# A change to a kernel

A Trainium2 kernel in raw Bass. Each change is traced through the code before it is run; then its result is given, and at the end why.

## The inputs

From the reference program:

~~~python
kernel_name = 'mk_prb_d1_jaxref_r8_62d4ed'
~~~

The reference program's inputs, by name, type and shape:

~~~text
L0_attn_x: float32 [8, 256, 128]
L0_attn_Wg: float32 [128, 128]
L0_attn_bg: float32 [128]
L0_attn_Wv: float32 [128, 128]
L0_attn_bv: float32 [128]
L0_attn_Wo: float32 [128, 128]
L0_attn_bo: float32 [128]
L0_ffn_Wg: float32 [128, 32]
L0_ffn_W1: float32 [32, 128, 64]
L0_ffn_W2: float32 [32, 64, 128]
L0_ffn_W3: float32 [32, 128, 64]
L0_ffn_Ws1: float32 [128, 128]
L0_ffn_Ws2: float32 [128, 128]
L0_ffn_Ws3: float32 [128, 128]
~~~

## The kernel

This version passes the check below. Parts that the changes do not touch are left out, as marked.

~~~python
import numpy as np
import concourse.bass as bass
from concourse import mybir
from contextlib import ExitStack
P = 128
def windowed_attention_and_routed_experts(nc, tokens_in, project_in, bias_in, out_bias_in, attn_out_in,
                                          up_in, down_in, tokens_out):
    f32, f32r, bf16 = mybir.dt.float32, mybir.dt.float32r, mybir.dt.bfloat16
    ALU = mybir.AluOpType
    ACT = mybir.ActivationFunctionType
    AX = mybir.AxisListType
    TILES = tokens_in.shape[1]
    D = tokens_in.shape[2]
    HEADS, HD = 16, 8
    SEQ_TILES = 2
    BANDS = SEQ_TILES + 1
    EXPERTS = 32
    TOP = 4
    PAIRS = up_in.shape[1]
    CHUNK_TILES = 4
    CHUNK = CHUNK_TILES * P
    CHUNKS = TILES // CHUNK_TILES
    SEQS = CHUNK_TILES // SEQ_TILES
    QUAD = 4
    GROUPS = SEQS * HEADS // QUAD
    CHUNK_HEADS = GROUPS * QUAD
    GPS = GROUPS // SEQS
    COL_TILE = 32
    QUADS = HEADS // QUAD
    OCTETS = GROUPS // 2
# ... lines 31 to 33 left out
    SEQ = SEQ_TILES * P
    LN_EPS, CORR_EPS = 1e-5, 1e-8
    G_RING, L_RING, T_RING = 4, 2, 4
    PROJ = project_in.shape[1]
    GL = D + EXPERTS
    ctx = ExitStack()
    with ctx:
# ... lines 41 to 55 left out
        up_hi = sb("up_hi", [P, PAIRS, 2, P], f32r)
        up_lo = sb("up_lo", [P, PAIRS, 2, P], f32r)
        STAGE = 1280
        up_stage = sb("up_stage", [P, 2, STAGE])
        down_hi = sb("down_hi", [P, PAIRS, D], f32r)
        down_lo = sb("down_lo", [P, PAIRS, D], f32r)
# ... lines 62 to 69 left out
        gates = outcome[:, :, :].rearrange("p a (t e) -> p (a t) e", e=EXPERTS)
        logits = gates
        ident = sb("ident", [P, P])
# ... lines 73 to 78 left out
        turned = y_sb
# ... lines 80 to 91 left out
        damp = [sb(f"damp{i}", [P, BANDS, P]) for i in range(T_RING)]
# ... lines 93 to 95 left out
        plain = [sb(f"plain{s}", [P, SEQ_TILES, HEADS, HD + 1]) for s in range(SEQS)]
# ... lines 97 to 105 left out
        stage_flat = up_stage[:, :, :].rearrange("p i a -> p (i a)")
        gate_row = [stage_flat[:, i * CHUNK:(i + 1) * CHUNK] for i in range(G_RING)]
        silu = xT[:, 0:CHUNK]
        hidden = [xT[:, (i + 1) * CHUNK:(i + 2) * CHUNK] for i in range(3)]
        hidden_slot = [k % 3 for k in range(PAIRS)]
        def early(buf, rows, cols, at=0):
# ... lines 112 to 131 left out
        with ExitStack() as early_ctx:
            xn, genes = (early_ctx.enter_context(nc.sbuf_tensor(name, [P, TILES, D], f32)) for name in ("xn", "genes"))
        hidden_lo += [sb(f"hidden_lo{i}", [P, CHUNK], f32r) for i in range(1, 3)]
        hidden_hi = [sb(f"hidden_hi{i}", [P, CHUNK], f32r) for i in range(3)]
        mixed = stage_flat[:, G_RING * CHUNK:(G_RING + 1) * CHUNK].rearrange("p (a b) -> p a b", a=2)
        squares = xn
        def flat(buf):
            return buf.rearrange({3: "p a b -> p (a b)", 4: "p a b c -> p (a b c)"}[len(buf.shape)])
        stage_c, stage_r, stage_d, stage_p = flat(corr2[1][:, :, :]), flat(row_log[1][:, :, :, :]), flat(
# ... lines 141 to 154 stand in the diff
        fresh_row = y_sb[:, 0:512].rearrange("p (t e) -> p t e", e=EXPERTS)
        H1, H3, Y, S0, S1, U, TA, TB = (pb(n) for n in ("H1", "H3", "Y", "S0", "S1", "U", "TA", "TB"))
        S = [S0, S1]
        XT = [S0, U, TA, TB]
        GENE_BANKS = [H1, H3]
        PARTS = [slice(0, CHUNK_TILES), slice(CHUNK_TILES, TILES)]
        gates_dram = nc.dram_tensor("gates_dram", (EXPERTS, TILES * P), f32, kind="Internal").ap()
        logs_dram = nc.dram_tensor("logs_dram", (TILES, HEADS, P), f32, kind="Internal").ap()
        planes_dram = nc.dram_tensor("planes_dram", (CHUNKS, 2, P, CHUNK), f32, kind="Internal").ap()
# ... lines 164 to 206 stand in the diff
        for kind, (first, count) in first_time.items():
            spacing = TURN / count * (0.93 if kind in pair_kinds else 1)
# ... lines 209 to 215 stand in the diff
                assert at < SLOTS_AHEAD + TURN, (kind, k)
# ... lines 217 to 275 stand in the diff
            ahead = todo[i][2]
            for kind, k, other in todo[i - 1::-1] if i else ():
                if kind in TB_KINDS:
                    return kind, k + (other - ahead) * TB_KINDS[kind]
            if todo is head:
                return None
            kind, k, other = [step for step in steps if step[0] in TB_KINDS][-1]
            return kind, k + (other - 1 - ahead) * TB_KINDS[kind]
# ... lines 284 to 290 stand in the diff
        xn_shift, squared, spread, bias_turned, out_bias = (sem(n) for n in (
            "xn_shift", "squared", "spread", "bias_turned", "out_bias"))
        piece_high, piece_low = sem("piece_high"), sem("piece_low")
        made = sem("made")
# ... lines 295 to 299 left out
        projected, genes_kept, valued, values_kept = (sem(n) for n in (
# ... lines 301 to 303 left out
        unit_ready, unit_turned, unit_high_kept, unit_low_kept = (sem(n) for n in (
# ... lines 305 to 308 left out
        shifted, prob_ready, chosen_ready, counted, gates_ready = (sem(n) for n in (
# ... lines 310 to 313 left out
        gates_turned, gates_kept, logs_turned, logs_kept = (sem(n) for n in (
            "gates_turned", "gates_kept", "logs_turned", "logs_kept"))
        gates_stored = [sem(f"gates_stored{i}") for i in range(2)]
# ... lines 317 to 342 left out
        def _(sp):
# ... lines 344 to 348 left out
            sp.dma_start(gene_b0[:, :], bias_in[0:D].partition_broadcast(P)).then_inc(proj_in, 16)
# ... lines 350 to 352 left out
            for i, (_, _, source, stage) in enumerate(pieces):
                sp.dma_start(stage, source).then_inc(w_in[i], 16)
                if i == 3:
                    sp.dma_start(value_b[:, :], bias_in[D:2 * D].rearrange("(p o) -> p o", o=1)).then_inc(consts_in, 16)
                    sp.dma_start(wo_b[:, :], out_bias_in.partition_broadcast(P)).then_inc(consts_in, 16)
                    sp.dma_start(wo[:, :], attn_out_in).then_inc(wo_in, 16)
            logs_rows = logs_dram.rearrange("t h p -> (t h) p")
            def logs_store(first, rows, at, part):
                sp.dma_start(logs_rows[first:first + rows, :], turned_log[0:rows, at, :]).then_inc(logs_stored[part], 16)
            def log_rows(c, g):
                s, q = g // GPS, g % GPS
# ... lines 364 to 369 stand in the diff
                sp.dma_start(planes_dram[q].rearrange("w r t -> r w t"),
                             planes[q % 2][:, :, :].bitcast(f32)).then_inc(plane_stored[q % 2], 16)
            def kq_load(c, s):
                sp.wait_ge(scored.sem, scored.after(c, (s + 1) * GPS * 2 - 1 - CHUNK_HEADS // 2))
                high, low = (planes_dram[bass.ds(c, 1), w, :, s * SEQ:(s + 1) * SEQ].rearrange(
                    "o (q r) t -> r (o q) t", q=QUADS) for w in range(2))
                for which, terms in ((0, (high, high, low)), (1, (high, low, high))):
                    rows = key_query[s][:, which, :, :].bitcast(f32)
                    for j, src in enumerate(terms):
                        sp.dma_start(rows[j + 1::4, :, :], src).then_inc(kq_ld[s], 16)
            def run(turn, todo):
                for i, (kind, k, ahead) in enumerate(todo):
# ... lines 382 to 384 left out
                    if kind == "rest_store":
                        sp.wait_ge(logs_kept, 2)
                        logs_store(64, P, 1, 1)
                        logs_store(64 + P, 64, 0, 1)
                    if kind == "kq_load":
                        if todo is head:
                            sp.wait_ge(cleared, 2)
                        kq_load(c, 1)
                    if kind == "kq_next" and todo is not last_turn:
                        kq_load(c + 1, 0)
                    if kind == "log_rows":
# ... lines 396 to 411 stand in the diff
                        for half in range(2):
                            row = gates_dram[2 * (k - 1) + half, bass.ds(c * CHUNK, CHUNK)]
                            sp.dma_start(gate_row[slot][half * 64:(half + 1) * 64, :],
                                         row.partition_broadcast(64)).then_inc(gate_ld[slot], 16)
                    if kind == "store":
                        sp.wait_ge(summed.sem, summed.after(c, 0))
                        sp.dma_start(tokens_out[:, bass.ds(c * CHUNK_TILES, CHUNK_TILES), :],
                                     x[:, bass.ds(c * CHUNK_TILES, CHUNK_TILES), :]).then_inc(stored, 16)
            sp.wait_ge(logs_kept, 1)
            logs_store(0, 64, 0, 0)
            plane_store(0)
            sp.wait_ge(logs_stored[0], 16)
            log_rows(0, 0)
            sp.wait_ge(plane_stored[0], 16)
            sp.wait_ge(cleared, 1)
# ... lines 427 to 432 stand in the diff
            for i in range(2):
                sp.wait_ge(plane_stored[i], 16 * CHUNKS // 2)
            with sp.Fori(0, CHUNKS - 1) as turn:
                run(turn, steps)
            run(CHUNKS - 1, last_turn)
            sp.wait_ge(stored, 16 * CHUNKS)
        @block.gpsimd
        def _(pool):
# ... lines 441 to 473 left out
            for s in range(SEQS):
# ... lines 475 to 479 left out
            def piece_rest(i):
# ... lines 481 to 491 stand in the diff
                pool.sem_inc(let_on, 1)
            def run(turn, todo):
                for i, (kind, k, ahead) in enumerate(todo):
                    c = turn + ahead if ahead else turn
                    if kind == "piece_rest":
                        piece_rest(k)
                    if kind == "clear":
                        pool.wait_ge(gates_ready, 2)
                        nc.gpsimd.memset(key_query[1][:, :, :, :].bitcast(f32), 0.0).then_inc(cleared, 1)
                    if kind == "build":
                        s = k
                        rows = bass.ds(c * CHUNK_TILES + s * SEQ_TILES, SEQ_TILES)
                        pool.wait_ge(tb_written["plain"].sem, tb_written["plain"].after(c, k - SEQS))
                        pool.wait_ge(mix_done.sem, mix_done.after(c, (s + 1) * GPS - 1 - GROUPS))
                        pool.wait_ge(damped.sem, damped.after(c, (s + 1) * GPS * QUAD - 1 - CHUNK_HEADS))
# ... lines 507 to 527 left out
                    if kind == "gate" and k >= 1:
                        slot = (k - 1) % G_RING
                        uses = (PAIRS - 1) // G_RING
                        pool.wait_ge(glu_done.sem, glu_done.after(c, k))
                        pool.wait_ge(gate_ld[slot], c * (32 * uses) + 32 * ((k - 1) // G_RING + 1))
# ... lines 533 to 538 stand in the diff
            run(CHUNKS - 1, last_turn)
        @block.scalar
        def _(act):
            for count in (damped, squared2, silu_done, high_done, y_kept):
                act.sem_inc(count.sem, count.per)
            def root(part):
                r = PARTS[part]
# ... lines 546 to 557 left out
            def square_genes(q):
                act.wait_ge(genes_kept, (q + 1) * CHUNK_TILES // 2)
                r = slice(q * CHUNK_TILES, (q + 1) * CHUNK_TILES)
                nc.scalar.activation(squares[:, r, :], genes[:, r, :], ACT.Square).then_inc(squared, 1)
# ... lines 562 to 565 left out
            def split(i):
                high, _, _, stage = pieces[i]
                act.wait_ge(w_in[i], 16)
                nc.scalar.activation(high, stage, ACT.Copy).then_inc(piece_high, 1)
            def unit_high(q):
# ... lines 571 to 573 left out
                bank = Y if q == 0 else TA
                nc.scalar.activation(planes[q % 2][:, 0, :], bank[:, :], ACT.Copy).then_inc(unit_high_kept, 1)
            def gene_roots(part):
                r = PARTS[part]
                act.wait_ge(norm2_ready, (1, CHUNKS)[part])
                nc.scalar.activation(norm[:, r, :], norm2[:, r, :], ACT.Sqrt).then_inc(norm_ready, 1)
            def gene_logs(part):
                r = PARTS[part]
                act.wait_ge(clamped, part + 1)
# ... lines 583 to 588 stand in the diff
                nc.scalar.activation(prob[:, r], shifted_logits[:, r], ACT.Exp).then_inc(prob_ready, 1)
# ... lines 590 to 599 left out
            unit_high(0)
            odd_rows(3)
            act.wait_ge(logs_turned, 1)
            nc.scalar.activation(turned_log[0:64, 0, :], S1[0:64, 0:P], ACT.Copy).then_inc(logs_kept, 1)
# ... lines 604 to 626 stand in the diff
                    if kind == "damp":
                        g, h = k // QUAD, k % QUAD
                        s = g // GPS
                        if h == 0:
                            act.wait_ge(log_ld[g % L_RING], c * (16 * GROUPS // L_RING) + 16 * (g // L_RING + 1))
                            act.wait_ge(built.sem, built.after(c, s))
                        act.wait_ge(correlated.sem, correlated.after(c, k - T_RING))
                        at = (g % GPS) * QUAD + h
                        rows = row_log[g % L_RING]
                        nc.scalar.activation(damp[k % T_RING][:, 0:2, :], rows[:, :, h, :], ACT.Tanh,
                                             bias=key_log[s][:, 0, at:at + 1])
                        nc.scalar.activation(damp[k % T_RING][:, 2, :], rows[:, 1, h, :], ACT.Tanh,
# ... lines 639 to 646 stand in the diff
                        act.wait_ge(logs_turned, 2)
                        act.wait_ge(logs_stored[0], 16)
# ... lines 649 to 658 stand in the diff
                            act.wait_ge(norm2_ready, CHUNKS)
# ... lines 660 to 663 left out
                        nc.scalar.activation(hidden_hi[slot][:, :], hidden[slot][:, :],
# ... lines 665 to 671 stand in the diff
                        nc.scalar.activation(corr2[g % 2][:, h, :], corr[g % 2][:, h, :], ACT.Square,
                                             scale=0.5).then_inc(squared2.sem, 1)
                    if kind == "plain_keep":
                        if k == 1 and todo is head:
                            act.wait_ge(logs_stored[0], 16)
                            act.wait_ge(logs_stored[1], 32)
                        act.wait_ge(tb_written["plain"].sem, tb_written["plain"].after(c, k))
                        act.wait_ge(norm_step.sem, norm_step.after(c, NORM_STEPS * (k + 1) - 1 - NORM_STEPS * SEQS))
                        nc.scalar.activation(plain[k][:, :, :, :].rearrange("p a b c -> p (a b c)"),
                                             TB[:, 0:SEQ_TILES * HEADS * (HD + 1)],
                                             ACT.Copy).then_inc(tb_read["plain"].sem, 1)
                    if kind == "silu":
                        act.wait_ge(up1_done.sem, up1_done.after(c, k))
                        act.wait_ge(glu_done.sem, glu_done.after(c, k - 1))
                        nc.scalar.activation(silu, H1[:, :], ACT.Silu).then_inc(silu_done.sem, 1)
                    if kind == "attend_keep":
                        act.wait_ge(tb_written["attend"].sem, tb_written["attend"].after(c, k))
                        nc.scalar.activation(attended_T[:, :], TB[:, 0:SEQ], ACT.Copy).then_inc(tb_read["attend"].sem, 1)
                    if kind == "y_keep":
                        act.wait_ge(down_done.sem, down_done.after(c, PAIRS - 1))
                        act.wait_ge(tb_written["finish"].sem, tb_written["finish"].after(c, -1))
# ... lines 693 to 700 left out
        def _(dve):
# ... lines 702 to 709 left out
            def token_stats(part):
                r = PARTS[part]
                tiles = range(r.start, r.stop)
                for t in tiles:
                    if t % CHUNK_TILES == 0:
                        dve.wait_ge(x_in[t // CHUNK_TILES], 16)
                    last = nc.vector.bn_stats(stats[:, t, :], x[:, t, :])
# ... lines 717 to 751 left out
            def sum_squares(q):
                r = slice(q * CHUNK_TILES, (q + 1) * CHUNK_TILES)
                dve.wait_ge(squared, q + 1)
                nc.vector.tensor_reduce(norm2[:, r, :], squares[:, r, :].rearrange("p t (h d) -> p t h d", d=HD),
                                        AX.X, ALU.add).then_inc(norm2_ready, 1)
# ... lines 757 to 781 left out
            def route_top(part):
                r = PARTS[part]
                here, count = slice(0, r.stop - r.start), r.stop - r.start
                for t in range(r.start, r.stop):
                    last = nc.vector.max(top8[:, t, :], logits[:, t, :])
                chain(last)
                chain(nc.vector.tensor_tensor(shifted_logits[:, here], logits[:, r, :],
                                              top8[:, r, 0:1].to_broadcast([P, count, EXPERTS]), ALU.subtract))
                nc.vector.tensor_tensor(per_tile[0][:, r], top8[:, r, TOP - 1], top8[:, r, 0],
                                        ALU.subtract).then_inc(fourth_ready, 1)
                if part:
                    dve.wait_ge(prob_ready, 1)
                nc.vector.tensor_scalar(shifted_logits[:, here], shifted_logits[:, here], -87.33, None,
                                        ALU.max).then_inc(shifted, 1)
                dve.wait_ge(fourth_ready, part + 1)
                chain(nc.vector.tensor_scalar(per_tile[0][:, r], per_tile[0][:, r], -87.33, None, ALU.max))
                dve.wait_ge(shifted, part + 1)
# ... lines 799 to 816 left out
            def route_weigh(part):
                r = PARTS[part]
                here, count = slice(0, r.stop - r.start), r.stop - r.start
                dve.wait_ge(prob_ready, part + 1)
                nc.vector.tensor_reduce(per_tile[2][:, r], prob[:, here], AX.X, ALU.add).then_inc(summed_prob, 1)
                dve.wait_ge(chosen_ready, part + 1)
                chain(nc.vector.tensor_tensor(spare[:, here], prob[:, here], chosen[:, r, :], ALU.mult))
                dve.wait_ge(summed_prob, part + 1)
                chain(nc.vector.reciprocal(per_tile[2][:, r], per_tile[2][:, r]))
                share = per_tile[2][:, r].unsqueeze(2).to_broadcast([P, count, EXPERTS])
                chain(nc.vector.tensor_tensor(spare[:, here], spare[:, here], share, ALU.mult))
            def route_gates(part):
                r = PARTS[part]
                here, count = slice(0, r.stop - r.start), r.stop - r.start
                dve.wait_ge(counted, part + 1)
                bank = (Y, TA)[part]
                place = bank[:, 0:count * EXPERTS].rearrange("p (t e) -> p t e", e=EXPERTS)
                nc.vector.scalar_tensor_tensor(out=gates[:, r, :], in0=place, scalar=float(CAPACITY),
                                               in1=spare[:, here], op0=ALU.is_le, op1=ALU.mult).then_inc(gates_ready, 1)
# ... lines 836 to 848 left out
            unit_low(0)
            dve.wait_ge(made, 5)
            route_top(0)
            route_ties(0)
# ... lines 853 to 868 stand in the diff
                    if kind == "unit_genes":
                        unit_genes(k + 1)
                    if kind == "unit_low":
                        unit_low(k + 1)
# ... lines 873 to 880 stand in the diff
                        route_choose(1)
                    if kind == "route_d":
                        route_weigh(1)
                    if kind == "route_e":
                        route_gates(1)
                    if kind == "low":
# ... lines 887 to 894 left out
                    if kind == "correlate":
                        g, h = k // QUAD, k % QUAD
                        dve.wait_ge(scored.sem, scored.after(c, k // 2))
# ... lines 898 to 904 stand in the diff
                            op1=ALU.mult).then_inc(correlated.sem, 1)
# ... lines 906 to 912 stand in the diff
                        dve.wait_ge(mix_turned.sem, mix_turned.after(c, k))
                        s, half = k // 2, k % 2
                        src = TA[:, :].rearrange("p (a h w) -> p a h w", h=8, w=16)[:, :, :, 0:HD + 1]
                        dst = sums[s][:, :, :, 8 * half:8 * half + 8, :].rearrange("p a b h w -> p (a b) h w")
                        nc.vector.tensor_copy(dst, src).then_inc(sums_kept.sem, 1)
                    if kind == "glu":
# ... lines 919 to 933 left out
                        dve.wait_ge(tb_written["fit"].sem, tb_written["fit"].after(c, k))
                        nc.vector.reciprocal(total[:, :], TB[:, 0:HEADS]).then_inc(tb_read["fit"].sem, 1)
                        dve.wait_ge(tb_read["fit"].sem, tb_read["fit"].after(c, k))
# ... lines 937 to 956 left out
                        dve.wait_ge(tb_read["plain"].sem, tb_read["plain"].after(c, k))
# ... lines 958 to 962 left out
                        dve.wait_ge(tb_written["attend"].sem, tb_written["attend"].after(c, k - 1))
# ... lines 964 to 971 left out
                        dve.wait_ge(tb_written["add_attended"].sem, tb_written["add_attended"].after(c, k))
# ... lines 973 to 975 left out
                                                x[:, r, :], ALU.add).then_inc(tb_read["add_attended"].sem, 1)
                    if kind == "finish_keep":
                        dve.wait_ge(tb_written["finish"].sem, tb_written["finish"].after(c, 0))
                        dve.wait_ge(tb_read["add_attended"].sem, tb_read["add_attended"].after(c, SEQS - 1))
# ... lines 980 to 983 left out
                        dve.sem_inc(tb_read["finish"].sem, 1)
# ... lines 985 to 990 left out
        def _(pe):
# ... lines 992 to 994 left out
            def turn_tokens(q):
                pe.wait_ge(xn_even, (q + 1) * CHUNK_TILES // 2)
                pe.wait_ge(xn_odd, (q + 1) * CHUNK_TILES // 2)
                for j in range(CHUNK_TILES):
                    last = nc.tensor.transpose(XT[q][:, j * P:(j + 1) * P], xn[:, q * CHUNK_TILES + j, :], ident[:, :])
                last.then_inc(xT_turned, 1)
            def project_genes(q):
                pe.wait_ge(xT_kept, q + 1)
                for i in range(q * CHUNK_TILES // 2, (q + 1) * CHUNK_TILES // 2):
                    if i >= 2:
                        pe.wait_ge(genes_kept, i - 1)
                    for j in range(2):
                        t = 2 * i + j
                        last = nc.tensor.matmul(GENE_BANKS[i % 2][:, j * GL:(j + 1) * GL], xT[:, t * P:(t + 1) * P],
                                                gene_w[:, :], start=True, stop=True, skip_group_check=True)
                    last.then_inc(projected, 1)
            def project_values(q):
                if q == 0:
                    pe.wait_ge(x_lo_kept, 1)
                elif q == 1:
                    pe.wait_ge(logs_kept, 1)
                else:
                    pe.wait_ge(values_kept, q - 1)
                for j in range(CHUNK_TILES):
                    t = q * CHUNK_TILES + j
                    last = nc.tensor.matmul(S[q % 2][:, j * P:(j + 1) * P], xT[:, t * P:(t + 1) * P],
                                            proj_w[:, GL:PROJ], start=True, stop=True, skip_group_check=True)
                last.then_inc(valued, 1)
            def turn_unit(q):
                pe.wait_ge(unit_ready, q + 1)
                bank = Y if q == 0 else TA
                for j in range(CHUNK_TILES):
                    last = nc.tensor.transpose(bank[:, j * P:(j + 1) * P], unit[:, q * CHUNK_TILES + j, :], ident[:, :])
                last.then_inc(unit_turned, 1)
            def count_places(part):
                r = PARTS[part]
                bank, width = (Y, TA)[part], (r.stop - r.start) * EXPERTS
                by_place = chosen.rearrange("p t e -> p (t e)")
                last = nc.tensor.matmul(bank[:, 0:width], upto_b[:, :], by_place[:, r.start * EXPERTS:r.stop * EXPERTS],
                                        start=True, stop=False, skip_group_check=True)
                for back in range(1, r.stop):
                    first = max(r.start, back)
                    last = nc.tensor.matmul(bank[:, (first - r.start) * EXPERTS:width], ones_b[:, :],
# ... lines 1038 to 1043 stand in the diff
                    "p t h -> p (t h)"), ident[:, :])
            turn_tokens(0)
            pe.wait_ge(ordered, 5)
            project_genes(0)
            turn_unit(0)
            pe.wait_ge(half_ready, 1)
# ... lines 1050 to 1067 stand in the diff
                    def take_tb():
                        before = use_before(todo, i)
# ... lines 1070 to 1072 left out
                    def take_ta():
                        kind, k = ta_before(todo, i) or (None, 0)
                        if kind == "unit_turn":
                            pe.wait_ge(unit_low_kept, k + 2)
                        if kind == "rest_turn":
                            pe.wait_ge(logs_kept, 2)
                        if kind == "count_rest":
                            pe.wait_ge(gates_ready, 2)
                        if kind == "gates_turn":
                            pe.wait_ge(gates_kept, 2)
                        if kind == "mix_turn":
                            pe.wait_ge(sums_kept.sem, sums_kept.after(c, k))
# ... lines 1085 to 1102 stand in the diff
                        count_places(1)
                    if kind == "unit_turn":
                        take_ta()
                        turn_unit(k + 1)
                    if kind == "rest_turn":
# ... lines 1108 to 1110 left out
                        turn_logs(TA[:, P:2 * P], range(3 * CHUNK_TILES, TILES)).then_inc(logs_turned, 1)
                    if kind == "score":
                        s, q = k // (2 * GPS), k % (2 * GPS) // 2
                        if k == 0 and todo is head:
                            pe.wait_ge(values_kept, CHUNKS)
# ... lines 1116 to 1122 left out
                        for i in range(2):
                            last = nc.tensor.matmul(S[i][:, SEQ:SEQ + P], keys[i][:, P:SEQ], queries[i][:, P:SEQ],
                                                    start=True, stop=True)
                        last.then_inc(scored.sem, 1)
                    if kind in ("mix_corr", "mix_square"):
# ... lines 1128 to 1138 left out
                        for t in range(SEQ_TILES):
                            for h in range(QUAD):
                                cols = slice(power * SEQ + t * P, power * SEQ + SEQ)
                                rhs = src[:, h, 0:SEQ] if t == 0 else src[:, h, SEQ:SEQ + P]
                                pair = v32[s][:, t, QUAD * half + h, 16 * side:16 * side + COL_TILE]
                                last = nc.tensor.matmul(U[h * COL_TILE:(h + 1) * COL_TILE, cols], pair, rhs,
# ... lines 1145 to 1170 left out
                                         skip_group_check=True).then_inc(tb_written["plain"].sem, 1)
# ... lines 1172 to 1176 left out
                                         stop=True).then_inc(tb_written["fit"].sem, 1)
# ... lines 1178 to 1182 left out
                        last.then_inc(tb_written["attend"].sem, 1)
                    if kind == "add_attended":
                        pe.wait_ge(tb_read["attend"].sem, tb_read["attend"].after(c, k))
# ... lines 1186 to 1189 left out
                        last.then_inc(tb_written["add_attended"].sem, 1)
# ... lines 1191 to 1227 left out
                        last.then_inc(tb_written["finish"].sem, 1)
# ... lines 1229 to 1237 left out
def kernel(L0_attn_x, L0_attn_Wg, L0_attn_bg, L0_attn_Wv, L0_attn_bv, L0_attn_Wo, L0_attn_bo, L0_ffn_Wg,
# ... lines 1239 to 1241 left out
    B, T, D = L0_attn_x.shape
    E, _, H = L0_ffn_W1.shape
# ... lines 1244 to 1265 left out
~~~

## The check

Each version is built for the chip and then run in the instruction-level simulator with its race detector on. The run must end, and the outputs must be finite and agree with the reference within bounds. A version can fail by a data race, a semaphore race, a deadlock, NaN or inf, wrong values, a read of memory that it has not written, or a refusal by the build. The simulator fills memory that was never written with NaN and refuses most reads of bytes that still belong to an earlier tile.

## Change 1, to the kernel above

~~~diff
--- before.py
+++ after.py
@@ -141,14 +141,14 @@
             corr[1][:, :, :]), flat(planes[1][:, :, :].bitcast(f32))
         pieces = [(high[:, a:b], low[:, a:b], source[:, a:b], stage) for high, low, source, a, b, stage in (
             (up_hi, up_lo, up_in, 16, 17, stage_r[:, 0:256]), (down_hi, down_lo, down_in, 16, 17, stage_r[:, 256:384]),
+            (up_hi, up_lo, up_in, 6, 9, stage_flat[:, 0:768]), (up_hi, up_lo, up_in, 9, 12, stage_flat[:, 768:1536]),
+            (up_hi, up_lo, up_in, 12, 16, stage_flat[:, 1536:2560]),
             (up_hi, up_lo, up_in, 0, 3, stage_c[:, 0:768]), (up_hi, up_lo, up_in, 3, 6, stage_c[:, 768:1536]),
             (down_hi, down_lo, down_in, 0, 4, stage_d[:, 0:512]), (down_hi, down_lo, down_in, 4, 8, stage_d[:, 512:1024]),
-            (up_hi, up_lo, up_in, 6, 9, stage_flat[:, 0:768]), (up_hi, up_lo, up_in, 9, 12, stage_flat[:, 768:1536]),
-            (up_hi, up_lo, up_in, 12, 16, stage_flat[:, 1536:2560]), (down_hi, down_lo, down_in, 8, 12, stage_p[:, 0:512]),
-            (down_hi, down_lo, down_in, 12, 16, stage_p[:, 512:1024]))]
+            (down_hi, down_lo, down_in, 8, 12, stage_p[:, 0:512]), (down_hi, down_lo, down_in, 12, 16, stage_p[:, 512:1024]))]
         pieces = [(flat(high), flat(low), flat(source), stage) for high, low, source, stage in pieces]
-        UP_PIECES = {0: range(16, 17), 2: range(0, 3), 3: range(3, 6), 6: range(6, 9), 7: range(9, 12), 8: range(12, 16)}
-        DOWN_PIECES = {1: range(16, 17), 4: range(0, 4), 5: range(4, 8), 9: range(8, 12), 10: range(12, 16)}
+        UP_PIECES = {0: range(16, 17), 2: range(6, 9), 3: range(9, 12), 4: range(12, 16), 5: range(0, 3), 6: range(3, 6)}
+        DOWN_PIECES = {1: range(16, 17), 7: range(0, 4), 8: range(4, 8), 9: range(8, 12), 10: range(12, 16)}
         up_piece, down_piece = ([next(i for i, pairs in table.items() if k in pairs) for k in range(PAIRS)]
                                 for table in (UP_PIECES, DOWN_PIECES))
         unit = genes
@@ -164,43 +164,43 @@
         TURN = CHUNK_HEADS // 2
         SLOTS_AHEAD = 8
         first_time = {
-            "score": (2.46, CHUNK_HEADS // 2),
-            "mix_corr": (5.45, GROUPS),
-            "mix_square": (5.45, GROUPS),
-            "mix_turn": (7.81, OCTETS),
-            "up1": (3.25, PAIRS),
-            "up3": (3.80, PAIRS),
-            "down": (8.14, PAIRS),
-            "plain": (2.17, SEQS),
-            "fit": (12.82, SEQS),
-            "attend": (14.14, SEQS),
-            "add_attended": (14.46, SEQS),
-            "finish": (23.57, 1),
-            "damp": (-0.24, CHUNK_HEADS),
-            "square": (1.62, CHUNK_HEADS),
-            "silu": (1.86, PAIRS),
-            "high": (4.04, PAIRS),
-            "plain_keep": (0.82, SEQS),
-            "attend_keep": (12.32, SEQS),
-            "y_keep": (20.90, 1),
-            "build": (-4.00, SEQS),
-            "correlate": (0.95, CHUNK_HEADS),
-            "mix_keep": (5.79, OCTETS),
-            "sum_keep": (6.62, OCTETS),
-            "glu": (2.21, PAIRS),
-            "low": (4.81, PAIRS),
-            "denominator": (10.68, SEQS),
-            "weigh": (11.23, SEQS),
-            "add_keep": (13.41, SEQS),
-            "finish_keep": (22.81, 1),
-            "window": (4.20, CHUNK_HEADS),
-            "gate": (7.10, PAIRS),
-            "bias": (11.88, 1),
-            "kq_next": (9.24, 1),
-            "kq_load": (2.01, 1),
-            "log_rows": (-4.00, GROUPS),
-            "gate_rows": (0.21, PAIRS),
-            "store": (22.26, 1),
+            "score": (0.31, CHUNK_HEADS // 2),
+            "mix_corr": (3.27, GROUPS),
+            "mix_square": (3.27, GROUPS),
+            "mix_turn": (6.26, OCTETS),
+            "up1": (1.56, PAIRS),
+            "up3": (2.03, PAIRS),
+            "down": (5.57, PAIRS),
+            "plain": (2.19, SEQS),
+            "fit": (11.07, SEQS),
+            "attend": (12.06, SEQS),
+            "add_attended": (12.42, SEQS),
+            "finish": (21.66, 1),
+            "damp": (1.09, CHUNK_HEADS),
+            "square": (2.63, CHUNK_HEADS),
+            "silu": (3.43, PAIRS),
+            "high": (5.08, PAIRS),
+            "plain_keep": (4.45, SEQS),
+            "attend_keep": (13.65, SEQS),
+            "y_keep": (21.80, 1),
+            "build": (2.37, SEQS),
+            "correlate": (1.92, CHUNK_HEADS),
+            "mix_keep": (6.77, OCTETS),
+            "sum_keep": (7.81, OCTETS),
+            "glu": (3.57, PAIRS),
+            "low": (5.54, PAIRS),
+            "denominator": (12.31, SEQS),
+            "weigh": (12.76, SEQS),
+            "add_keep": (14.60, SEQS),
+            "finish_keep": (23.77, 1),
+            "window": (2.91, CHUNK_HEADS),
+            "gate": (5.75, PAIRS),
+            "bias": (8.95, 1),
+            "kq_next": (8.89, 1),
+            "kq_load": (0.31, 1),
+            "log_rows": (-3.14, GROUPS),
+            "gate_rows": (0.37, PAIRS),
+            "store": (21.09, 1),
         }
         pair_kinds = ("up1", "up3", "silu", "glu", "gate", "high", "low", "down", "gate_rows")
         timed = []
@@ -209,7 +209,7 @@
             for k in range(count):
                 at = first + k * spacing
                 if kind == "build" and k == 1:
-                    at = 11.44
+                    at = 7.68
                 if kind == "correlate":
                     at = first + k // 2 + 0.1 * (k % 2)
                 at = max(at, 0)
@@ -217,59 +217,52 @@
                 timed.append((at, kind, k))
         timed.sort(key=lambda step: (step[0] - SLOTS_AHEAD) % TURN)
         steps = [(kind, k, 1 if at < SLOTS_AHEAD else 0) for at, kind, k in timed]
+        head_first = {
+        }
         head_only = [
-            (0.00, ("gates_keep", 0, 1)),
-            (0.00, ("split", 4, 1)),
-            (0.00, ("route_a", 0, 1)),
-            (0.17, ("split", 5, 1)),
-            (0.17, ("rest_keep", 0, 1)),
-            (0.19, ("route_b", 0, 1)),
-            (0.24, ("gates_turn", 0, 1)),
-            (0.27, ("route_c", 0, 1)),
-            (0.29, ("piece_rest", 4, 1)),
-            (0.34, ("piece_rest", 5, 1)),
-            (0.38, ("split", 6, 1)),
-            (0.40, ("split", 7, 1)),
-            (0.57, ("split", 8, 1)),
-            (0.73, ("out_bias", 0, 1)),
-            (0.75, ("gates_store", 0, 1)),
-            (0.95, ("rest_turn", 0, 1)),
-            (0.98, ("route_d", 0, 1)),
-            (1.23, ("expose", 0, 1)),
-            (1.40, ("split", 9, 1)),
-            (1.41, ("piece_rest", 6, 1)),
-            (1.48, ("count_rest", 0, 1)),
-            (1.64, ("plane_store", 0, 1)),
-            (1.65, ("split", 10, 1)),
-            (1.72, ("piece_rest", 7, 1)),
-            (1.78, ("route_e", 0, 1)),
-            (1.94, ("unit_genes", 0, 1)),
-            (2.01, ("gates_store", 1, 1)),
-            (2.47, ("gates_keep", 1, 1)),
-            (2.66, ("unit_high", 0, 1)),
-            (2.69, ("unit_low", 0, 1)),
-            (3.50, ("piece_rest", 8, 1)),
-            (3.74, ("unit_genes", 1, 1)),
-            (3.80, ("kq_load", 0, 1)),
-            (3.94, ("gates_turn", 1, 1)),
-            (4.28, ("unit_high", 1, 1)),
-            (4.31, ("unit_genes", 2, 1)),
-            (4.36, ("unit_low", 1, 1)),
-            (4.38, ("unit_turn", 0, 1)),
-            (4.64, ("rest_store", 0, 1)),
-            (4.69, ("piece_rest", 9, 1)),
-            (5.06, ("unit_high", 2, 1)),
-            (5.28, ("unit_low", 2, 1)),
-            (5.56, ("unit_turn", 1, 1)),
-            (5.63, ("piece_rest", 10, 1)),
-            (6.84, ("plane_store", 1, 1)),
-            (7.14, ("unit_turn", 2, 1)),
-            (7.92, ("plane_store", 2, 1)),
-            (7.99, ("clear", 0, 1)),
+            (0.00, ("out_bias", 0, 1)),
+            (0.01, ("split", 7, 1)),
+            (0.02, ("split", 8, 1)),
+            (0.03, ("split", 9, 1)),
+            (0.04, ("split", 10, 1)),
+            (0.50, ("rest_turn", 0, 1)),
+            (0.55, ("rest_keep", 0, 1)),
+            (0.60, ("rest_store", 0, 1)),
+            (0.70, ("piece_rest", 5, 1)),
+            (0.90, ("piece_rest", 6, 1)),
+            (1.10, ("piece_rest", 7, 1)),
+            (1.30, ("piece_rest", 8, 1)),
+            (1.50, ("piece_rest", 9, 1)),
+            (1.80, ("piece_rest", 10, 1)),
+            (0.30, ("route_b", 0, 1)),
+            (1.30, ("route_c", 0, 1)),
+            (2.00, ("count_rest", 0, 1)),
+            (2.10, ("route_d", 0, 1)),
+            (2.60, ("route_e", 0, 1)),
+            (2.80, ("gates_turn", 0, 1)),
+            (2.90, ("gates_keep", 0, 1)),
+            (3.00, ("gates_store", 0, 1)),
+            (3.10, ("clear", 0, 1)),
+            (3.30, ("kq_load", 0, 1)),
+            (3.50, ("unit_genes", 0, 1)),
+            (3.90, ("unit_turn", 0, 1)),
+            (4.10, ("unit_high", 0, 1)),
+            (4.30, ("unit_low", 0, 1)),
+            (4.50, ("plane_store", 0, 1)),
+            (5.00, ("unit_genes", 1, 1)),
+            (5.40, ("unit_turn", 1, 1)),
+            (5.60, ("unit_high", 1, 1)),
+            (5.80, ("unit_low", 1, 1)),
+            (6.00, ("plane_store", 1, 1)),
+            (6.50, ("unit_genes", 2, 1)),
+            (6.90, ("unit_turn", 2, 1)),
+            (7.10, ("unit_high", 2, 1)),
+            (7.30, ("unit_low", 2, 1)),
+            (7.50, ("plane_store", 2, 1)),
         ]
-        head = [step for at, step in sorted(
-            [(at, (kind, k, 1)) for at, kind, k in timed if at < SLOTS_AHEAD and kind != "kq_load"] + head_only,
-            key=lambda step: step[0])]
+        head = [(at - first_time[kind][0] + head_first.get(kind, first_time[kind][0]), (kind, k, 1))
+                for at, kind, k in timed if at < SLOTS_AHEAD and kind != "kq_load"]
+        head = [step for at, step in sorted(head + head_only, key=lambda step: step[0])]
         last_turn = [step for step in steps if step[2] == 0]
         TB_KINDS = {"plain": SEQS, "fit": SEQS, "attend": SEQS, "add_attended": SEQS, "finish": 1}
         def use_before(todo, i):
@@ -284,7 +277,7 @@
         TA_KINDS = ("unit_turn", "rest_turn", "count_rest", "gates_turn", "mix_turn")
         def ta_before(todo, i):
             return next(((kind, k) for kind, k, _ in (todo[i - 1::-1] if i else ())
-                         if kind in TA_KINDS and (kind, k) != ("gates_turn", 0)), None)
+                         if kind in TA_KINDS), None)
         x_in = [sem(f"x_in{i}") for i in range(CHUNKS)]
         proj_in, consts_in, wo_in = sem("proj_in"), sem("consts_in"), sem("wo_in")
         w_in = [sem(f"w_in{i}") for i in range(len(pieces))]
@@ -364,6 +357,14 @@
                 sp.wait_ge(damped.sem, damped.after(c, QUAD * (g - L_RING) + QUAD - 1))
                 src = logs_dram[bass.ds(c * CHUNK_TILES + s * SEQ_TILES, SEQ_TILES), q * QUAD:(q + 1) * QUAD, :]
                 sp.dma_start(row_log[g % L_RING][:, :, :, :], src.partition_broadcast(P)).then_inc(log_ld[g % L_RING], 16)
+            def gates_store(part):
+                sp.wait_ge(gates_kept, part + 1)
+                chunks = slice(0, 1) if part == 0 else slice(1, CHUNKS)
+                by_quarter = gates_dram.rearrange("e (c b p) -> b e c p", b=4, p=P)
+                by_chunk = turned.rearrange("r (c p) -> r c p", p=P)
+                for b in range(4):
+                    sp.dma_start(by_quarter[b][:, chunks], by_chunk[b * EXPERTS:(b + 1) * EXPERTS, chunks]).then_inc(
+                        gates_stored[part], 16)
             def plane_store(q):
                 sp.wait_ge(unit_high_kept, q + 1)
                 sp.wait_ge(unit_low_kept, q + 1)
@@ -396,16 +397,7 @@
                         if not (todo is head and k < L_RING):
                             log_rows(c, k)
                     if kind == "gates_store":
-                        sp.wait_ge(gates_kept, k + 1)
-                        part = slice(0, 1) if k == 0 else slice(1, CHUNKS)
-                        by_quarter = gates_dram.rearrange("e (c b p) -> b e c p", b=4, p=P)
-                        by_chunk = turned.rearrange("r (c p) -> r c p", p=P)
-                        for b in range(4):
-                            sp.dma_start(by_quarter[b][:, part], by_chunk[b * EXPERTS:(b + 1) * EXPERTS, part]).then_inc(
-                                gates_stored[k], 16)
-                        if k == 0:
-                            sp.wait_ge(gates_stored[0], 16 * 4)
-                            sp.wait_ge(piece_low, 9)
+                        gates_store(1)
                     if kind == "gate_rows" and k >= 1:
                         slot = (k - 1) % G_RING
                         sp.wait_ge(gated_done.sem, gated_done.after(c, k - 1 - G_RING))
@@ -427,6 +419,9 @@
             kq_load(0, 0)
             sp.wait_ge(piece_low, 2)
             log_rows(0, 1)
+            gates_store(0)
+            sp.wait_ge(gates_stored[0], 16 * 4)
+            sp.wait_ge(piece_low, 5)
             run(-1, head)
             sp.wait_ge(logs_stored[1], 32)
             sp.wait_ge(gates_stored[1], 16 * 4)
@@ -481,11 +476,13 @@
                 high, low, _, stage = pieces[i]
                 pool.wait_ge(piece_high, i + 1)
                 nc.gpsimd.tensor_tensor(low, stage, high.bitcast(f32), ALU.subtract).then_inc(piece_low, 1)
-            pool.wait_ge(unit_ready, 1)
-            for i in range(4):
+            for i in range(2):
+                piece_rest(i)
+            pool.wait_ge(chosen_ready, 1)
+            for i in range(2, 5):
                 piece_rest(i)
             pool.wait_ge(filled, n[0])
-            pool.wait_ge(values_kept, CHUNKS)
+            pool.wait_ge(values_kept, 1)
             pool.wait_ge(half_ready, 1)
             outside = pool.to_reg(-1.0)
             def go():
@@ -533,6 +530,7 @@
                         nc.gpsimd.tensor_tensor(hidden[hidden_slot[k]], hidden[hidden_slot[k]],
                                                 gate_row[slot][:, :], ALU.mult).then_inc(gated_done.sem, 1)
             run(-1, head)
+            pool.wait_ge(values_kept, CHUNKS)
             pool.wait_ge(half_ready, 2)
             with pool.Fori(0, CHUNKS - 1) as turn:
                 run(turn, steps)
@@ -583,6 +581,10 @@
                 nc.scalar.activation(norm[:, r, :], norm[:, r, :], ACT.Ln, scale=CORR_EPS ** -0.5).then_inc(logged, 1)
                 act.wait_ge(logged, part + 1)
                 nc.scalar.activation(half_log[:, r, :], norm[:, r, :], ACT.Copy, scale=0.5).then_inc(half_ready, 1)
+            def gates_keep(part):
+                act.wait_ge(gates_turned, part + 1)
+                bank, cols = ((Y, slice(0, P)), (TA, slice(P, CHUNKS * P)))[part]
+                nc.scalar.activation(turned[:, cols], bank[:, 0:cols.stop - cols.start], ACT.Copy).then_inc(gates_kept, 1)
             def expose(part):
                 r = slice(0, PARTS[part].stop - PARTS[part].start)
                 act.wait_ge(shifted, part + 1)
@@ -604,23 +606,28 @@
             keep_tokens(1)
             keep_tokens(2)
             keep_tokens(3)
+            expose(0)
             keep_high(1)
             split(0)
             split(1)
             square_genes(1)
             keep_high(2)
+            split(2)
             keep_values(0)
             square_genes(2)
             keep_high(3)
+            split(3)
+            square_genes(3)
+            gates_keep(0)
+            split(4)
             keep_values(1)
-            square_genes(3)
-            split(2)
+            gene_roots(1)
             keep_values(2)
-            gene_roots(1)
-            split(3)
+            split(5)
             keep_values(3)
             gene_logs(1)
-            expose(0)
+            expose(1)
+            split(6)
             def run(turn, todo):
                 for i, (kind, k, ahead) in enumerate(todo):
                     c = turn + ahead if ahead else turn
@@ -639,8 +646,6 @@
                                              bias=key_log[s][:, 1, at:at + 1]).then_inc(damped.sem, 1)
                     if kind == "unit_high":
                         unit_high(k + 1)
-                    if kind == "expose":
-                        expose(1)
                     if kind == "split":
                         split(k)
                     if kind == "rest_keep":
@@ -649,10 +654,7 @@
                         nc.scalar.activation(turned_log[:, 1, :], TA[:, 0:P], ACT.Copy)
                         nc.scalar.activation(turned_log[0:64, 0, :], TA[0:64, P:2 * P], ACT.Copy).then_inc(logs_kept, 1)
                     if kind == "gates_keep":
-                        act.wait_ge(gates_turned, k + 1)
-                        bank, cols = ((Y, slice(0, P)), (TA, slice(P, CHUNKS * P)))[k]
-                        nc.scalar.activation(turned[:, cols], bank[:, 0:cols.stop - cols.start],
-                                             ACT.Copy).then_inc(gates_kept, 1)
+                        gates_keep(1)
                     if kind == "high":
                         if k == 0 and todo is head:
                             act.wait_ge(unit_turned, 1)
@@ -665,7 +667,7 @@
                                              ACT.Copy).then_inc(high_done.sem, 1)
                     if kind == "square":
                         if k == QUAD and todo is head:
-                            act.wait_ge(piece_low, 4)
+                            act.wait_ge(piece_low, 7)
                         g, h = k // QUAD, k % QUAD
                         act.wait_ge(correlated.sem, correlated.after(c, k))
                         act.wait_ge(mix_done.sem, mix_done.after(c, g - 2))
@@ -853,16 +855,17 @@
             keep_genes(1)
             route_choose(0)
             keep_genes(2)
+            route_weigh(0)
+            sum_squares(1)
+            route_gates(0)
             keep_low(1)
             keep_genes(3)
-            sum_squares(1)
             keep_low(2)
             sum_squares(2)
+            sum_squares(3)
             keep_low(3)
-            sum_squares(3)
+            route_top(1)
             gene_norms(1)
-            route_weigh(0)
-            route_gates(0)
             def run(turn, todo):
                 for i, (kind, k, ahead) in enumerate(todo):
                     c = turn + ahead if ahead else turn
@@ -873,8 +876,6 @@
                     if kind == "out_bias":
                         dve.wait_ge(bias_turned, 1)
                         nc.vector.tensor_tensor(wo_b[:, :], H1[:, 0:D], wo_b[:, :], ALU.add).then_inc(out_bias, 1)
-                    if kind == "route_a":
-                        route_top(1)
                     if kind == "route_b":
                         route_ties(1)
                     if kind == "route_c":
@@ -898,7 +899,7 @@
                         dve.wait_ge(windowed.sem, windowed.after(c, k))
                         dve.wait_ge(mix_done.sem, mix_done.after(c, g - 2))
                         if k == QUAD and todo is head:
-                            dve.wait_ge(piece_low, 6)
+                            dve.wait_ge(piece_low, 9)
                         nc.vector.scalar_tensor_tensor(
                             out=corr[g % 2][:, h, :], in0=damp[k % T_RING][:, :, :].rearrange("p a b -> p (a b)"),
                             scalar=1.0, in1=S[k % 2][:, 0:BANDS * P], op0=ALU.add,
@@ -906,7 +907,7 @@
                     if kind == "mix_keep":
                         dve.wait_ge(mix_done.sem, mix_done.after(c, 2 * k + 1))
                         if k == 0 and todo is head:
-                            dve.wait_ge(piece_low, 9)
+                            dve.wait_ge(piece_low, 5)
                         dve.wait_ge(mix_turned.sem, mix_turned.after(c, k - 1))
                         nc.vector.tensor_copy(mixed.rearrange("p a b -> p (a b)"), U[:, :]).then_inc(mix_kept.sem, 1)
                     if kind == "sum_keep":
@@ -1038,6 +1039,14 @@
                                             by_place[:, (first - back) * EXPERTS:(r.stop - back) * EXPERTS],
                                             start=False, stop=back == r.stop - 1, skip_group_check=True)
                 last.then_inc(counted, 1)
+            def turn_gates(part):
+                pe.wait_ge(gates_ready, part + 1)
+                for j in range(PARTS[part].start // CHUNK_TILES, PARTS[part].stop // CHUNK_TILES):
+                    at = (j - part) * P
+                    last = nc.tensor.transpose(
+                        (Y, TA)[part][:, at:at + P],
+                        gates[:, CHUNK_TILES * j:CHUNK_TILES * (j + 1), :].rearrange("p t e -> p (t e)"), ident[:, :])
+                last.then_inc(gates_turned, 1)
             def turn_logs(out, tiles):
                 width = len(tiles) * HEADS
                 return nc.tensor.transpose(out[0:width, :], half_log[:, tiles.start:tiles.stop, :].rearrange(
@@ -1050,18 +1059,21 @@
             turn_logs(S1[:, 0:P], range(0, CHUNK_TILES)).then_inc(logs_turned, 1)
             for q in range(1, CHUNKS):
                 turn_tokens(q)
+            project_genes(1)
+            project_values(0)
+            project_genes(2)
+            pe.wait_ge(made, 5)
+            pe.wait_ge(unit_low_kept, 1)
+            pe.wait_ge(chosen_ready, 1)
+            count_places(0)
+            project_genes(3)
+            turn_gates(0)
             for q in range(1, CHUNKS):
-                project_genes(q)
-            for q in range(CHUNKS):
                 project_values(q)
             pe.wait_ge(genes_kept, TILES // 2)
             pe.wait_ge(spread, 1)
             pe.wait_ge(wo_in, 16)
             nc.tensor.matmul(H1[:, 0:D], value_bb[:, :], wo[:, :], start=True, stop=True).then_inc(bias_turned, 1)
-            pe.wait_ge(made, 5)
-            pe.wait_ge(unit_low_kept, 1)
-            pe.wait_ge(chosen_ready, 1)
-            count_places(0)
             def run(turn, todo):
                 for i, (kind, k, ahead) in enumerate(todo):
                     c = turn + ahead if ahead else turn
@@ -1085,18 +1097,8 @@
                         if todo is head and kind is None:
                             pe.wait_ge(x_lo_kept, 3)
                     if kind == "gates_turn":
-                        pe.wait_ge(gates_ready, k + 1)
-                        if k == 0:
-                            pe.wait_ge(unit_low_kept, 1)
-                        else:
-                            take_ta()
-                        for j in range(PARTS[k].start // CHUNK_TILES, PARTS[k].stop // CHUNK_TILES):
-                            at = (j - k) * P
-                            last = nc.tensor.transpose(
-                                (Y, TA)[k][:, at:at + P],
-                                gates[:, CHUNK_TILES * j:CHUNK_TILES * (j + 1), :].rearrange("p t e -> p (t e)"),
-                                ident[:, :])
-                        last.then_inc(gates_turned, 1)
+                        take_ta()
+                        turn_gates(1)
                     if kind == "count_rest":
                         take_ta()
                         pe.wait_ge(chosen_ready, 2)
~~~

### Trace

1. The hunks, in order.
- Pieces: the three `stage_flat` pieces move to indices 2, 3, 4; `stage_c` becomes 5, 6 and `stage_d` 7, 8. `UP_PIECES` and `DOWN_PIECES` follow.
- `first_time`: new slot numbers for every kind. `build` k=1 moves to 7.68.
- `head_only` and `head`: a new merged order, with an empty `head_first`. `gates_turn 0`, `gates_keep 0`, `route_a` and `expose` leave the head.
- `ta_before`: the exclusion of `("gates_turn", 0)` goes.
- SP: `gates_store(part)` becomes a function. Part 0 runs before the head, followed by `piece_low` 5.
- Pool: pieces 0, 1 run first, then `chosen_ready` 1, then 2 to 4. `values_kept` 1 is awaited before the head and CHUNKS after it.
- Act: `gates_keep` becomes a function. `expose`, `split`, `square_genes` and `keep_values` are reordered; `square` waits `piece_low` 7.
- DVE: `route_weigh(0)`, `route_gates(0)` and `route_top(1)` move; `correlate` waits 9 and `mix_keep` waits 5.
- PE: `count_places(0)` and `turn_gates(0)` (bank Y) move among the projections; the head's `gates_turn` handles only part 1 (bank TA).

2. Piece indices. Widths: up 6:9 is 3*2*128 = 768, up 9:12 is 768, up 12:16 is 1024, which fills `stage_flat` to 2560. `UP_PIECES` 2, 3, 4, 5, 6 match ranges 6:9, 9:12, 12:16, 0:3, 3:6. `DOWN_PIECES` 7 and 8 match 0:4 and 4:8. Does each stage get freed before reuse? `row_log[1]` waits 2 (pieces 0, 1). `gate_row` and `mixed` wait 5 (pieces 2 to 4). `corr2[1]` waits 7 (pieces 5, 6). `corr[1]` waits 9 (pieces 7, 8). Each threshold is the piece index plus one, so these close.

3. Pool without `unit_ready` 1. `piece_rest(0)` waits `piece_high` 1, from `split(0)` on Act, issued after `expose(0)`. `expose(0)` waits `shifted` 1, which DVE raises in `route_top(0)`, after `unit_low(0)`. The old order is still implied.

4. Prologue deadlock? PE runs `project_genes(1)`, `project_values(0)`, `project_genes(2)`, `count_places(0)`, `project_genes(3)`, `turn_gates(0)`. `project_genes(2)` has i=4, 5 and waits `genes_kept` 3, 4, supplied by DVE's `keep_genes(1)`. `count_places(0)` needs `chosen_ready` 1 from `route_choose(0)`, next on DVE. `route_gates(0)` needs `counted` 1; DVE first passes `sum_squares(1)`, which needs `squared` 2 from Act after `genes_kept` 4. `project_genes(3)` waits `genes_kept` 5, 6, supplied by `keep_genes(2)`, before `route_gates(0)`. Act's `gates_keep(0)` comes after `square_genes(3)`, which waits `genes_kept` 8 from `keep_genes(3)`. DVE passes `route_gates(0)` on `counted` 1 and reaches that. No cycle here.

5. Scratch reuse between parts. `expose(1)` overwrites `prob[:, 0:12]`, including what `route_weigh(0)` reads. It waits `shifted` 2, raised in `route_top(1)`, which follows `route_weigh(0)`, whose prob product is chained and whose sum is awaited through `summed_prob`. `route_top(1)` overwrites `shifted_logits` after `route_weigh(0)` has waited `prob_ready` 1. Both close.

6. `turned` is `y_sb`, and so is `fresh_row`. `gates_keep(0)` writes columns 0 to 127. The uses of `fresh_row` are among lines left out, so nothing is concluded from it.

7. Bank Y: `turn_unit(0)`, then `count_places(0)` after `unit_low_kept` 1, then `turn_gates(0)` after `gates_ready` 1, raised by the DVE read of Y. Ordered.

8. `values_kept` 1 on Pool: head builds have c = -1 + 1 = 0. Pool's `gate` writes `hidden` inside xT, but only after `glu_done`, downstream of up1 matmuls issued after `project_values(3)`; the Trainium skill's tensor engine page says matmuls complete in program order. `score` k=0 also waits `values_kept` CHUNKS. Closes for the gate; the body of `build` is left out.

9. Bank TA in the head. `head_first` is empty, so every timed step keeps its own slot. `mix_turn` has OCTETS = 4 uses, spacing 16/4 = 4, so k=0 is at 6.26, below 8, and k=1 is at 10.26, outside the head. TA order on PE: `rest_turn` 0.50, `count_rest` 2.00, `gates_turn` 2.80, `unit_turn 0` 3.90, `unit_turn 1` 5.40, `mix_turn 0` 6.26, `unit_turn 2` 6.90. In the old table `unit_turn 2` was at 7.14 and `mix_turn 0` at 7.81, so this pair is swapped. The first use meets `kind is None` and waits `x_lo_kept` 3. `count_rest` waits `logs_kept` 2, `gates_turn` waits `gates_ready` 2, and `unit_turn 0` waits `gates_kept` 2; each supplier sits earlier in its own queue.

10. What does `unit_turn 2` wait for? `take_ta()` calls `ta_before`, which returns the nearest earlier TA use, `("mix_turn", 0)`. The code then runs `pe.wait_ge(sums_kept.sem, sums_kept.after(c, k))` with c = 0, k = 0. The increment comes from DVE's `sum_keep`: `nc.vector.tensor_copy(dst, src).then_inc(sums_kept.sem, 1)`. Priming of such counters covers uses before the first, as in `after(c, k - T_RING)`; use 0 needs its real increment.

11. Where is `sum_keep 0` on DVE? At 7.81. The head's DVE order near it is `unit_genes 2` (6.50), `mix_keep 0` (6.77), `unit_low 2` (7.30), `sum_keep 0` (7.81). `unit_low 2` calls `unit_low(3)`. Its body is left out, but it makes the low part of the unit turned into TA, and `take_ta` releases TA on `unit_low_kept` k+2, so it consumes that bank. It must therefore follow `turn_unit(3)`, directly through `unit_turned` 4 or through Act's `unit_high(3)`.

12. Could `sum_keep 0` overtake? No: DVE is in order, and a blocked wait holds its queue. Could `turn_unit(3)` come earlier on PE? No: `take_ta()` precedes it, and there is one PE stream. The cycle is PE `unit_turn 2` -> `sums_kept` from DVE `sum_keep 0` -> behind DVE `unit_low(3)` -> `turn_unit(3)` on PE.

13. Is that point reached? `mix_turn 0` waits `unit_low_kept` 3 from `unit_low 1` (5.80) and needs `mix_kept` from 6.77, both ahead of 7.30 on DVE. Neither breaks the cycle. Act's `unit_high 2` (7.10) and SP's `plane_store 2` (7.50) stall behind it.

14. Remaining head items. `clear` (3.10) waits `gates_ready` 2 from `route_e` (2.60), and `kq_load` follows at 3.30. Second-sequence scores start at 0.31 + 8 = 8.31, outside the head. No further fault.

15. Weighing. The piece renumbering and the moved routing hold in the printed lines. The interleaving of `mix_turn 0` before `unit_turn 2`, with `sum_keep 0` after `unit_low 2`, gives a circular wait fixed by program order on every schedule. The one inferred link is that `unit_low` waits for its transpose. The forecast is a deadlock in the head.

Verdict before the run: it deadlocks (chance of passing: 5 in 100).

### Result

The version deadlocked.

~~~text
DeadlockException: Deadlock detected!
simulate(): machine quiescent with 13 timeline(s) still parked — deadlock:
  Core 0: DVE waits for PL, PL waits for DVE.
  The program has branches, so an instruction said to be still to come may never run.
  Core 0: DVE is stuck at I-2395 (EventSemaphore, just before kernel.py:903): windowed (Sem185) is 33 and must be >= 34. PL I-613 (TensorScalarAffineSelect, kernel.py:522) would add 1, but comes 3 instructions after I-609, where PL is stuck; 62 more instructions would add to it.
  Core 0: PL is stuck at I-609 (Memset, kernel.py:497): gates_ready (Sem159) is 1 and must be >= 2. DVE I-2408 (TensorScalarPtr, kernel.py:836) would add 1, but comes 8 instructions after I-2395, where DVE is stuck.
  Core 0: PE is stuck at I-3455 (Matmult, kernel.py:1124): correlated (Sem186) is 33 and must be >= 34. DVE I-2396 (TensorScalarPtr, kernel.py:903) would add 1, but comes 1 instruction after I-2395, where DVE is stuck; 62 more instructions would add to it.
  Core 0: ACT is stuck at I-1292 (Activation, 
~~~

## Trying a fix

DVE's `correlate` 1 (slot 2.02) needs `windowed` 34, its second real window; `window` 1 is at 3.41 on Pool, behind `clear` at 3.10. `clear` needs `gates_ready` 2 from `route_e`, at 2.60 behind that `correlate`. PE's wait follows; the ACT line is cut. The change's slots compare different queues. `clear` belongs after `window` 1. Same slip elsewhere: `gates_turn` (2.80) likely follows `up1` 1 (2.44), waiting for `silu` 0 behind `gates_keep`; `unit_turn` 0 follows `mix_square` 0, needing `square` 3 behind `unit_high` 0; `unit_turn` 1 likely follows `up1` 4, needing `silu` 3 behind `unit_high` 1; `unit_turn` 2 has the cycle of steps 9 to 13. Moving these five one-time slots leaves the new steady order alone.

~~~diff
--- before.py
+++ after.py
@@ -240,21 +240,21 @@
             (2.10, ("route_d", 0, 1)),
             (2.60, ("route_e", 0, 1)),
-            (2.80, ("gates_turn", 0, 1)),
+            (2.40, ("gates_turn", 0, 1)),
             (2.90, ("gates_keep", 0, 1)),
             (3.00, ("gates_store", 0, 1)),
-            (3.10, ("clear", 0, 1)),
+            (3.50, ("clear", 0, 1)),
             (3.30, ("kq_load", 0, 1)),
             (3.50, ("unit_genes", 0, 1)),
-            (3.90, ("unit_turn", 0, 1)),
+            (3.20, ("unit_turn", 0, 1)),
             (4.10, ("unit_high", 0, 1)),
             (4.30, ("unit_low", 0, 1)),
             (4.50, ("plane_store", 0, 1)),
             (5.00, ("unit_genes", 1, 1)),
-            (5.40, ("unit_turn", 1, 1)),
+            (4.90, ("unit_turn", 1, 1)),
             (5.60, ("unit_high", 1, 1)),
             (5.80, ("unit_low", 1, 1)),
             (6.00, ("plane_store", 1, 1)),
             (6.50, ("unit_genes", 2, 1)),
-            (6.90, ("unit_turn", 2, 1)),
+            (6.20, ("unit_turn", 2, 1)),
             (7.10, ("unit_high", 2, 1)),
             (7.30, ("unit_low", 2, 1)),
~~~

`window` 1 now releases `correlate` 1 and then `route_e` before `clear`. Each transpose precedes the PE step that needed work behind its copy, and `mix_turn` 0 follows `unit_turn` 2, waiting for `unit_low_kept` 4. Walking the printed queues through the head finds no further cycle. Buffer sizes and semaphore counts stay. The risk lies in left-out waits and scratch aliases, which may race under the new order, and in the loop's untested table. A pass is somewhat more likely than not. Chance of passing: 66 in 100.

The patched version passed the check.

The run confirms that the five moved slots together let the head end and pass; it was not run on a chip. It tested no move alone, so only `clear` answers a printed message. The other four are unproven and rest on left-out waits; "needing `square` 3" lacks the "likely" it needed. The patch cures the fault and adds no wait. It gives up `clear` before `window` 1.

## Why change 1 failed

A wait holds back everything behind it on its engine, so a slot number orders steps only within one queue. A one-time step that waits must therefore stand behind every step of its own queue that its supplier's queue needs before it reaches the supplier.

Before the change `correlate` 1 also preceded `route_e` on DVE, at 1.05 against 1.78. What protected the head was `clear` at 7.99, well behind `window` 1 at 4.70 on Pool.

The Trainium skill's PSUM page calls the VectorE and GpSimdE queues strict FIFO, so a chip would hang too (not run).

The trace in hindsight. The forecast was right, but by a wrong cause: steps 10 to 12 blame `unit_turn 2` against `sum_keep 0`. Step 13 asks whether that point is reached and lets it pass after checking only the waits of `mix_turn 0`; the run never gets that far.

Step 14 is false: "No further fault". It noted `clear` at 3.10 and `route_e` at 2.60 but did not place window 1 or correlate 1 beside them. Step 15's "the moved routing hold in the printed lines" is false for the same reason.

The trace's own cycle would come later and rests on the left-out body of `unit_low`, so no run shows it. The patched version does not have it: `unit_turn` 2 at 6.20 precedes `mix_turn` 0 at 6.26.

To carry over. When a static issue order over several in-order engines is renumbered, list each engine's queue side by side and, for every one-off step with a wait such as `clear`, check what its supplier's queue must pass first and whether that needs something behind the waiting step.
